# A change to a kernel

A Trainium2 kernel in raw Bass. Each change is traced through the code before it is run; then its result is given, and at the end why.

## The inputs

From the reference program:

~~~python
kernel_name = 'mk_cond_resid_d2_seqx_r2_25264b'
_drawn_inputs = setup_inputs
def setup_inputs(seed: int=0):
    np.random.seed(seed)
    _w = jnp.asarray
    def _rec_inputs():
        import jax
        import jax.numpy as jnp
        _rk = jax.random.key(seed)
        x = -7.109e-05 + 0.9999 * jax.random.normal(jax.random.fold_in(_rk, 1), (32, 512, 512), jnp.float32)
        _lenS = 512 - jax.random.randint(jax.random.fold_in(_rk, 7), (32,), 0, max(1, 512 // 4) + 1, jnp.int32)
        _lenS2 = 512 - jax.random.randint(jax.random.fold_in(_rk, 8), (32,), 0, max(1, 512 // 4) + 1, jnp.int32)
        itok_B_0_8 = jax.random.randint(jax.random.fold_in(_rk, 11), (32,), 0, 9, jnp.int32)
        itok_B_0_30 = jax.random.randint(jax.random.fold_in(_rk, 12), (32,), 0, 31, jnp.int32)
        return (x, itok_B_0_8, itok_B_0_30)
    x, itok_B_0_8, itok_B_0_30 = _rec_inputs()
    def _L0_cond_setup():
        import jax, jax.numpy as jnp
        import numpy as np
        LN_EPS = 1e-05
        key = jax.random.key(seed)
        ks = jax.random.split(key, 8)
        B, S, H, A, L = (32, 1024, 512, 128, 10)
        return {'hidden_states': jax.random.normal(ks[0], (B, S, H), dtype=jnp.float32), 'language_ids': jax.random.randint(ks[1], (B,), 0, L, dtype=jnp.int64), 'W1': jax.random.normal(ks[2], (L, H, A), dtype=jnp.float32) * (1.0 / np.sqrt(H)), 'b1': jnp.zeros((L, A), dtype=jnp.float32), 'W2': jax.random.normal(ks[3], (L, A, H), dtype=jnp.float32) * (1.0 / np.sqrt(A)), 'b2': jnp.zeros((L, H), dtype=jnp.float32), 'gamma': jnp.ones((L, H), dtype=jnp.float32), 'beta': jnp.zeros((L, H), dtype=jnp.float32)}
    _L0_cond_all = _L0_cond_setup()
    _L0_cond_in = {k: v for k, v in _L0_cond_all.items() if k in ('W1', 'b1', 'W2', 'b2', 'gamma', 'beta')}
    del _L0_cond_all
    def _L1_cond_setup():
        import jax, jax.numpy as jnp
        import numpy as np
        C, I, O = (32, 512, 512)
        B, T = (64, 256)
        key = jax.random.key(seed)
        kx, kc, kw, kb = jax.random.split(key, 4)
        x = jax.random.normal(kx, (B, T, I), dtype=jnp.float32)
        cat_ids = jax.random.randint(kc, (B,), 0, C)
        W = 0.02 * jax.random.normal(kw, (C, I, O), dtype=jnp.float32)
        b = jnp.zeros((C, O), dtype=jnp.float32)
        return {'x': x, 'cat_ids': cat_ids, 'W': W, 'b': b}
    _L1_cond_all = _L1_cond_setup()
    _L1_cond_in = {k: v for k, v in _L1_cond_all.items() if k in ('W', 'b')}
    del _L1_cond_all
    return {'x': x, 'itok_B_0_8': itok_B_0_8, 'itok_B_0_30': itok_B_0_30, 'L0_cond_W1': _L0_cond_in['W1'], 'L0_cond_b1': _L0_cond_in['b1'], 'L0_cond_W2': _L0_cond_in['W2'], 'L0_cond_b2': _L0_cond_in['b2'], 'L0_cond_gamma': _L0_cond_in['gamma'], 'L0_cond_beta': _L0_cond_in['beta'], 'L1_cond_W': _L1_cond_in['W'], 'L1_cond_b': _L1_cond_in['b']}
def setup_inputs(seed=0):
    import zlib
    import numpy as np
    out = dict(_drawn_inputs(seed))
    spreads = {'L0_cond_b1': (0.0, 0.1),
     'L0_cond_b2': (0.0, 0.1),
     'L0_cond_gamma': (1.0, 0.2),
     'L0_cond_beta': (0.0, 0.1),
     'L1_cond_b': (0.0, 0.1)}
    factors = {}
    for name, (base, spread) in spreads.items():
        noise = np.random.default_rng([zlib.crc32(name.encode()), seed]).standard_normal(out[name].shape)
        drawn = base * np.exp(spread * noise) if base else spread * noise
        out[name] = jnp.asarray(drawn.astype(out[name].dtype))
    for name, factor in factors.items():
        out[name] = (out[name] * factor).astype(out[name].dtype)
    return out
~~~

## The kernel

This version passes the check below. Parts that the changes do not touch are left out, as marked.

~~~python
import concourse.bass as bass
from concourse import mybir
from contextlib import ExitStack
class Step:
    def __init__(self, h, p):
        self.h, self.p = h, p
    def sample(self, back):
        return 2 * self.h + (self.p - back)
    def pairs(self, back):
        return self.h + (self.p - back) // 2
    def count(self, per, back, more):
        return (2 * per) * self.h + (per * (self.p - back) + more)
    def since(self, k):
        return 2 * self.h + self.p >= k if isinstance(self.h, int) else k <= 2
def adapter_then_conditional_linear(nc, x, lang_ids, cat_ids, W1, b1, W2, b2, gamma, beta, W, b, out):
    F32 = mybir.dt.float32
    F32R = mybir.dt.float32r
    I32 = mybir.dt.int32
    ALU = mybir.AluOpType
    ACT = mybir.ActivationFunctionType
    S, T, H = x.shape
    L, _, A = W1.shape
    G = W.shape[0]
    P = 128
    NT = T // P
    NC = H // P
    NP = 2 * NC + 1
    EPS = 1e-5
    assert A == P and NT == 4 and NC == 4 and S % 2 == 0
    NQ, SQ = 4, 32
    NB = T // SQ
    x_rows = x.rearrange("s (t p) h -> s p t h", p=P)
# ... lines 33 to 36 left out
    def quad(n):
        return slice(n * SQ, (n + 1) * SQ)
    ctx = ExitStack()
    with ctx:
        def sb(name, shape, dt=F32):
            return ctx.enter_context(nc.sbuf_tensor(name, shape, dt))
        def bank(name):
            return ctx.enter_context(nc.psum_tensor(name, [P, 512], F32))
        def sem(name):
            return ctx.enter_context(nc.semaphore(name))
        x_tok = [sb(f"x_tok{i}", [P, NT, H]) for i in range(2)]
        w1_raw = [sb(f"w1_raw{i}", [P, NC, A]) for i in range(2)]
        w2_raw = [sb(f"w2_raw{i}", [P, H]) for i in range(2)]
        w_raw = [sb(f"w_raw{i}", [P, NC, H]) for i in range(2)]
        b2_bc = [sb(f"b2_bc{i}", [P, H]) for i in range(2)]
        b_bc = [sb(f"b_bc{i}", [P, H]) for i in range(2)]
        params = [sb(f"params{i}", [P, NP]) for i in range(2)]
        x_quad = [sb(f"x_quad{i}", [P, NB, NC * SQ]) for i in range(2)]
        xT = [sb(f"xT{i}", [P, NC, T]) for i in range(2)]
        w2_hi = [sb(f"w2_hi{i}", [P, H], F32R) for i in range(2)]
        w2_lo = [sb(f"w2_lo{i}", [P, H], F32R) for i in range(2)]
        hT_hi = sb("hT_hi", [P, T], F32R)
# ... lines 59 to 73 left out
        out_half = [sb(f"out_half{i}", [P, NT // 2, H]) for i in range(2)]
# ... lines 75 to 83 left out
        d_bank = [bank(f"d_bank{i}") for i in range(2)]
        o_bank = [bank(f"o_bank{i}") for i in range(2)]
# ... lines 86 to 88 left out
        def norm_bank(k, c):
            return y_bank[c - 2] if c >= 2 and not k.since(2) else n_bank[c % 2]
        def by_chunk(k):
            return k.since(2) and not (isinstance(k.h, int) and k.h == S // 2)
        def down_bank(t):
            return [d_bank[1], *y_bank, d_bank[0]][t]
        lang_in = sem("lang_in")
        cat_in = sem("cat_in")
        rows_in = sem("rows_in")
        first_x_in = sem("first_x_in")
        first_b1_in = sem("first_b1_in")
        xq_in = [sem(f"xq_in{i}") for i in range(2)]
        x_in = [sem(f"x_in{i}") for i in range(2)]
        w1_in = [sem(f"w1_in{i}") for i in range(2)]
        w2_in = [sem(f"w2_in{i}") for i in range(2)]
        b2_in = [sem(f"b2_in{i}") for i in range(2)]
        params_in = [sem(f"params_in{i}") for i in range(2)]
        w_in = [sem(f"w_in{i}") for i in range(2)]
        b_in = [sem(f"b_in{i}") for i in range(2)]
# ... lines 108 to 111 left out
        down_done = sem("down_done")
# ... lines 113 to 118 left out
        relu_done = sem("relu_done")
# ... lines 120 to 124 left out
        xT_done = sem("xT_done")
        x1_done = sem("x1_done")
# ... lines 127 to 136 left out
        diag_done = sem("diag_done")
        x_b2_done = sem("x_b2_done")
        w_lo_done = sem("w_lo_done")
        OUT_CREDIT = 2
        STORE_CREDIT = 16
        block = ctx.enter_context(nc.Block())
        @block.sync
        def _(sp):
            def sample_id(which, s, count):
                return sp.value_load(ids[0:1, which, bass.ds(s, 1)], min_val=0, max_val=count - 1)
            def load_x_quads(s, p):
                for n in (0, 1):
                    sp.dma_start(x_quad[p][quad(n), :, :],
                                 x_quads[bass.ds(s, 1), n].rearrange("o j b f -> j (o b) f")
                                 ).then_inc(xq_in[p], 16)
            def load_x(s, p):
                sp.dma_start(x_tok[p][:, :, :], x_rows[bass.ds(s, 1)].rearrange("o p t h -> p (o t) h")
                             ).then_inc(x_in[p], 16)
# ... lines 155 to 169 left out
            def load_b(g, p):
                sp.dma_start(b_bc[p][:, :], b[bass.ds(g, 1)].to_broadcast([P, H])).then_inc(b_in[p], 16)
            def store(k, back, half, lo=0, hi=2):
                sp.wait_ge(out_done, k.count(NT, back, 2 * half + hi + OUT_CREDIT))
                dst = out_rows[bass.ds(k.sample(back), 1)].rearrange("o p t h -> p (o t) h")
                sp.dma_start(dst[:, 2 * half + lo:2 * half + hi, :], out_half[half][:, lo:hi, :]
                             ).then_inc(stored[half], 16)
            def step(h, p, loads=True, w_load=True, turn=True, linear=True):
                k, q = Step(h, p), 1 - p
                if loads:
                    lang = sample_id(0, k.sample(-1), L)
                if w_load:
                    cat_w = sample_id(1, k.sample(0), G)
                if turn:
                    cat_b = sample_id(1, k.sample(1), G)
                if loads:
                    sp.wait_ge(xT_done, k.count(NC, 0, 0))
                    load_x_quads(k.sample(-1), q)
                    sp.wait_ge(y_done, k.count(NT, 0, 0))
                    load_w2(lang, q)
                if w_load:
                    if k.since(2):
                        sp.wait_ge(w_lo_done, k.count(NC, 1, 0))
                    load_w(cat_w, p)
                if loads:
# ... lines 195 to 197 left out
                if turn:
                    if k.since(2):
                        sp.wait_ge(out_done, k.count(NT, 2, OUT_CREDIT))
                    load_b(cat_b, q)
                if linear:
                    store(k, 2, 0)
                if loads:
                    sp.wait_ge(x1_lo_done, k.count(NC, 0, 0))
                    load_params(lang, q)
                if linear:
# ... lines 208 to 226 left out
            sp.dma_start(params[0][:, 0:2 * NC],
                         param_table[:, bass.ds(lang0, 1), 0:2 * NC].rearrange("p o n -> p (o n)")
                         ).then_inc(params_in[0], 16)
            load_params(lang1, 1)
            step(0, 1, linear=False)
            with sp.Fori(1, S // 2 - 1) as h:
                step(h, 0)
                step(h, 1)
            step(S // 2 - 1, 0)
            step(S // 2 - 1, 1, loads=False)
            step(S // 2, 0, loads=False, w_load=False)
            last = Step(S // 2, 1)
            store(last, 2, 0)
            store(last, 2, 1, 0, 1)
            store(last, 2, 1, 1, 2)
            sp.wait_ge(stored[0], 16 * S + STORE_CREDIT)
            sp.wait_ge(stored[1], 16 * (S + 1) + STORE_CREDIT)
        @block.gpsimd
        def _(pool):
# ... lines 246 to 250 left out
            def low_w2(p, count):
                pool.wait_ge(w2_hi_done, count)
                pool.tensor_tensor(w2_lo[p][:, :], w2_raw[p][:, :], w2_hi[p][:, :].bitcast(F32),
                                   ALU.subtract).then_inc(w2_lo_done, 1)
            def step(h, p, adapter=True, turn=True, follow=True):
                k, q = Step(h, p), 1 - p
                def plus_identity():
                    pool.wait_ge(w_in[q], 16 * k.pairs(1) + 16)
                    raw = w_raw[q][:, :, :]
                    blocks = bass.AP(raw.tensor, raw.offset, [[NC * H, P], [H + 1, NC], [NC, P]])
# ... lines 261 to 263 left out
                def plus_b2(t):
                    if t == 0:
                        pool.wait_ge(x_in[p], 16 * k.pairs(0) + 16)
                        pool.wait_ge(b2_in[p], 16 * k.pairs(0) + 16)
                        if not k.since(2):
                            pool.wait_ge(first_xT_turned, k.count(NC, 0, NC))
                    pool.tensor_tensor(x_tok[p][:, t, :], x_tok[p][:, t, :], b2_bc[p][:, :],
                                       ALU.add).then_inc(x_b2_done, 1)
                def low_w(c):
                    if c % 2 == 0:
                        pool.wait_ge(w_hi_done, k.count(2, 1, c // 2 + 1))
                    pool.tensor_tensor(w_lo[q][:, c, :], w_raw[q][:, c, :],
                                       w_hi[q][:, c, :].bitcast(F32), ALU.subtract).then_inc(w_lo_done, 1)
# ... lines 277 to 288 left out
                else:
# ... lines 290 to 292 left out
                        plus_b2(0)
                        plus_b2(1)
                    if turn:
                        for c in range(NC):
                            low_w(c)
                    if adapter:
                        plus_b2(2)
                        plus_b2(3)
                if follow:
                    low_w2(q, k.count(1, -1, 1))
            pool.wait_ge(ident_done, 3)
            step(0, 0, turn=False, follow=False)
            step(0, 1)
            with pool.Fori(1, S // 2 - 1) as h:
                step(h, 0)
                step(h, 1)
            step(S // 2 - 1, 0)
            step(S // 2 - 1, 1, follow=False)
            step(S // 2, 0, adapter=False, follow=False)
        @block.scalar
        def _(act):
            def high_w2(p, pairs, k=None):
                act.wait_ge(w2_in[p], 16 * pairs + 16)
                if k is not None and k.since(1):
                    act.wait_ge(down_done, k.count(NT, 0, 0))
                act.activation(w2_hi[p][:, :], w2_raw[p][:, :], ACT.Copy).then_inc(w2_hi_done, 1)
            def high_w2_of_next(k):
                high_w2(1 - k.p, k.pairs(-1), k)
            def normalise(k, t):
                if t == 0:
                    act.wait_ge(rstd_done, k.count(1, 0, 0))
                    if k.since(2):
                        act.wait_ge(nT_done, k.count(NC, 1, 0))
                dst, src = norm[:, t, :], y[:, t, :]
                if by_chunk(k):
                    dst, src = (dst.rearrange("p (c f) -> p c f", c=NC), src.rearrange("p (f c) -> p c f", c=NC))
                act.activation(dst, src, ACT.Identity, scale=rstd[:, t:t + 1],
                               bias=neg_mean_rstd[:, t:t + 1]).then_inc(norm_done, 1)
            def high_w(k, c):
                q = 1 - k.p
                if c == 0:
                    if k.since(2):
                        act.wait_ge(out_done, k.count(NT, 2, OUT_CREDIT))
                    act.wait_ge(diag_done, k.count(1, 0, 0))
                act.activation(w_hi[q][:, c:c + 2, :], w_raw[q][:, c:c + 2, :], ACT.Copy).then_inc(w_hi_done, 1)
            def high_x1(k, c):
                q = 1 - k.p
                if c == 0:
                    act.wait_ge(params_in[q], 16 * k.pairs(1) + 16)
                act.wait_ge(x1_done, k.count(NC, 1, c + 1))
                act.activation(x1T_hi[q][:, c, :], norm_bank(k, c)[:, :], ACT.Identity,
                               bias=params[q][:, NC + c:NC + c + 1]).then_inc(x1_hi_done, 1)
            def relu(k):
                act.wait_ge(up_done, k.count(1, 0, 1))
                if k.since(1):
                    act.wait_ge(params_in[k.p], 16 * k.pairs(0) + 16)
                else:
                    act.wait_ge(first_b1_in, 16)
                act.activation(d_bank[0][:, :], d_bank[0][:, :], ACT.Relu,
                               bias=params[k.p][:, 2 * NC:NP]).then_inc(relu_done, 1)
                act.wait_ge(relu_done, k.count(1, 0, 1))
                act.activation(hT_hi[:, :], d_bank[0][:, :], ACT.Copy).then_inc(h_hi_done, 1)
            def square(k, t):
                act.wait_ge(y_done, k.count(NT, 0, t + 1))
                act.wait_ge(mean_done, k.count(NT, 0, t + 1))
                act.activation(squares[:, t, :], y[:, t, :], ACT.Square, bias=neg_mean[:, t:t + 1],
                               accum_out=sq_sum[:, t:t + 1]).then_inc(sq_done, 1)
            def deviation(k):
                act.wait_ge(sq_done, k.count(NT, 0, NT))
                act.activation(std[:, :], sq_sum[:, :], ACT.Sqrt, scale=1.0 / H,
                               bias=eps[:, 0:1]).then_inc(std_done, 1)
            def step(h, p, adapter=True, follow=True):
                k = Step(h, p)
                high_w(k, 0)
                for t in range(NT):
                    normalise(k, t)
                high_w(k, 2)
                if follow:
                    load_next_x_quads(k)
                if adapter:
                    relu(k)
                high_x1(k, 0)
                high_x1(k, 1)
                if follow:
                    high_w2_of_next(k)
                if adapter:
                    square(k, 0)
                    square(k, 1)
                    square(k, 2)
                high_x1(k, 2)
                high_x1(k, 3)
                if adapter:
                    square(k, 3)
                    deviation(k)
            def load_x_quads(s, p):
                for n in (2, 3):
                    act.dma_start(x_quad[p][quad(n), :, :],
                                  x_quads[bass.ds(s, 1), n].rearrange("o j b f -> j (o b) f")
                                  ).then_inc(xq_in[p], 16)
            def load_next_x_quads(k):
                act.wait_ge(xT_done, k.count(NC, 0, 0))
                load_x_quads(k.sample(-1), 1 - k.p)
            act.dma_start(x_tok[0][:, 2:4, :], x_rows[0, :, 2:4, :]).then_inc(x_in[0], 16)
            act.dma_start(param_rows[:, 0:H], gamma).then_inc(rows_in, 16)
            act.dma_start(param_rows[:, H:2 * H], beta).then_inc(rows_in, 16)
# ... lines 398 to 401 left out
            def copy_first_xT(p, c):
                act.wait_ge(first_xT_turned, NC * p + c + 1)
                act.activation(xT[p][:, c, :], first_xT_bank(c)[:, :], ACT.Copy).then_inc(xT_done, 1)
            for c in range(NC):
                copy_first_xT(0, c)
            high_w2(0, 0)
            relu(k0)
            load_next_x_quads(k1)
            copy_first_xT(1, 0)
            copy_first_xT(1, 1)
            high_w(k1, 0)
# ... lines 413 to 427 left out
            high_x1(k1, 3)
            deviation(k1)
            high_w2_of_next(k1)
            with act.Fori(1, S // 2 - 1) as h:
                step(h, 0)
                step(h, 1)
            step(S // 2 - 1, 0)
            step(S // 2 - 1, 1, follow=False)
            step(S // 2, 0, adapter=False, follow=False)
        @block.vector
        def _(dve):
            STATS = 5
# ... lines 440 to 444 left out
                dve.wait_ge(table_turned, 1)
                dve.tensor_copy(param_table[:, :, :], d_bank[1][:, 0:NP * L].rearrange("p (n l) -> p l n", l=L)
                                ).then_inc(table_done, 1)
            def turn_x(k, c):
                p = k.p % 2
                if c == 0:
                    dve.wait_ge(xq_in[p], 16 * NQ * k.pairs(0))
                dve.transpose(xT[p][:, c, :].rearrange("p (b j) -> p b j", j=SQ),
                              x_quad[p][:, :, c::NC]).then_inc(xT_done, 1)
            def low_h(k):
                dve.wait_ge(h_hi_done, k.count(1, 0, 1))
                dve.tensor_tensor(hT_lo[:, :], d_bank[0][:, :], hT_hi[:, :].bitcast(F32),
                                  ALU.subtract).then_inc(h_lo_done, 1)
            def y_tile(k, t):
                dve.wait_ge(down_done, k.count(NT, 0, t + 1))
                dve.wait_ge(x_b2_done, k.count(NT, 0, t + 1))
                if k.since(1) and not k.since(2):
                    dve.wait_ge(norm_done, t + 1)
                dve.scalar_tensor_tensor(y[:, t, :], down_bank(t)[:, :], 1.0, x_tok[k.p][:, t, :],
                                         ALU.mult, ALU.add, accum_out=y_sum[:, t:t + 1]
                                         ).then_inc(y_done, 1)
            def mean(k, t):
# ... lines 467 to 469 left out
            def y_pair(k, i):
                if i == 0 and k.since(2):
                    dve.wait_ge(norm_done, k.count(NT, 0, 0))
                y_tile(k, 2 * i)
                y_tile(k, 2 * i + 1)
                mean(k, 2 * i)
                mean(k, 2 * i + 1)
            def variance(k):
                dve.tensor_scalar(neg_mean_copy, y_sum[:, :], -1.0 / H, None, ALU.mult).then_inc(stat_done, 1)
                dve.wait_ge(sq_done, k.count(NT, 0, NT))
                dve.tensor_scalar(var_eps, sq_sum[:, :], 1.0 / H, EPS, ALU.mult, ALU.add).then_inc(stat_done, 1)
            def inverse_deviation(k):
                dve.wait_ge(std_done, k.count(1, 0, 1))
                dve.reciprocal(r0[:, :], std[:, :]).then_inc(stat_done, 1)
                dve.wait_ge(stat_done, k.count(STATS, 0, 3))
                dve.scalar_tensor_tensor(newton, r0[:, :], -0.5, var_eps, ALU.mult, ALU.mult).then_inc(stat_done, 1)
                dve.wait_ge(stat_done, k.count(STATS, 0, 4))
                dve.tensor_tensor(newton2, newton, r0[:, :], ALU.mult).then_inc(stat_done, 1)
                dve.wait_ge(stat_done, k.count(STATS, 0, 5))
                dve.scalar_tensor_tensor(rstd[:, :], newton2, 1.5, r0[:, :], ALU.add, ALU.mult
                                         ).then_inc(rstd_only_done, 1)
                dve.wait_ge(rstd_only_done, k.count(1, 0, 1))
                dve.tensor_tensor(neg_mean_rstd[:, :], neg_mean_copy, rstd[:, :], ALU.mult
                                         ).then_inc(rstd_done, 1)
            def x1(k, c):
                q = 1 - k.p
                if c == 0:
                    dve.wait_ge(params_in[q], 16 * k.pairs(1) + 16)
                dve.wait_ge(nT_done, k.count(NC, 1, c + 1))
                dve.scalar_tensor_tensor(norm_bank(k, c)[:, :], norm_bank(k, c)[:, :], params[q][:, c:c + 1],
                                         xT[q][:, c, :], ALU.mult, ALU.add).then_inc(x1_done, 1)
            def low_x1(k, c):
                q = 1 - k.p
                dve.wait_ge(x1_hi_done, k.count(NC, 1, c + 1))
                dve.scalar_tensor_tensor(x1T_lo[q][:, c, :], norm_bank(k, c)[:, :],
                                         params[q][:, NC + c:NC + c + 1], x1T_hi[q][:, c, :].bitcast(F32),
                                         ALU.add, ALU.subtract).then_inc(x1_lo_done, 1)
            def output(k, t):
                dve.wait_ge(linear_done, k.count(NT, 2, t + 1))
                if t == 0:
                    dve.wait_ge(b_in[k.p], 16 * k.pairs(2) + 16)
                if t % 2 == 0:
                    dve.wait_ge(stored[t // 2], k.count(16, 2, STORE_CREDIT))
                dve.tensor_tensor(out_half[t // 2][:, t % 2, :], o_bank[t % 2][:, :], b_bc[k.p][:, :],
                                  ALU.add).then_inc(out_done, 1)
            def step(h, p, adapter=True):
                k = Step(h, p)
                if adapter:
                    turn_x(k, 0)
                    turn_x(k, 1)
                output(k, 0)
                if adapter:
                    turn_x(k, 2)
                    turn_x(k, 3)
                output(k, 1)
                x1(k, 0)
                if adapter:
                    low_h(k)
                x1(k, 1)
                low_x1(k, 0)
                low_x1(k, 1)
                output(k, 2)
                if adapter:
                    y_pair(k, 0)
                    y_pair(k, 1)
                x1(k, 2)
                x1(k, 3)
                low_x1(k, 2)
                low_x1(k, 3)
                output(k, 3)
                if adapter:
                    variance(k)
                    inverse_deviation(k)
# ... lines 543 to 551 left out
            for c in (2, 3):
                dve.wait_ge(first_xT_turned, NC + c + 1)
                dve.tensor_copy(xT[1][:, c, :], first_xT_bank(c)[:, :]).then_inc(xT_done, 1)
            variance(k0)
            inverse_deviation(k0)
            low_h(k1)
            y_pair(k1, 0)
            y_pair(k1, 1)
            x1(k1, 0)
            x1(k1, 1)
# ... lines 562 to 564 left out
            x1(k1, 3)
            low_x1(k1, 2)
            low_x1(k1, 3)
            variance(k1)
            inverse_deviation(k1)
            with dve.Fori(1, S // 2) as h:
                step(h, 0)
                step(h, 1)
            step(S // 2, 0, adapter=False)
            for t in range(NT):
                output(Step(S // 2, 1), t)
        @block.tensor
        def _(pe):
            def split_product(acc, lhs_hi, lhs_lo, rhs_hi, rhs_lo, first, last):
                pe.matmul(acc, lhs_hi, rhs_hi, start=first, stop=False)
                pe.matmul(acc, lhs_hi, rhs_lo, start=False, stop=False)
                return pe.matmul(acc, lhs_lo, rhs_hi, start=False, stop=last)
# ... lines 582 to 584 left out
            def turn_norm(k, c):
                if c == 0:
                    pe.wait_ge(norm_done, k.count(NT, 0, 0))
                if k.since(2):
                    pe.wait_ge(x1_lo_done, k.count(NC, 1, c - 1))
                elif c >= 2:
                    pe.wait_ge(y_done, NT + c)
                for t in range(NT):
                    ins = pe.transpose(norm_bank(k, c)[:, t * P:(t + 1) * P],
                                       norm[:, t, c * P:(c + 1) * P] if by_chunk(k) else norm[:, t, c::NC],
                                       ident[:, :])
                ins.then_inc(nT_done, 1)
            def up(k):
                pe.wait_ge(w1_in[k.p], 16 * k.pairs(0) + 16)
                if k.since(1):
                    pe.wait_ge(y_done, k.count(NT, 0, 0))
                for c in range(NC):
                    pe.wait_ge(xT_done, k.count(NC, 0, c + 1))
                    ins = pe.matmul(d_bank[0][:, :], w1_raw[k.p][:, c, :], xT[k.p][:, c, :],
                                    start=c == 0, stop=c == NC - 1)
                ins.then_inc(up_done, 1)
            def down(k):
                pe.wait_ge(h_lo_done, k.count(1, 0, 1))
                pe.wait_ge(w2_lo_done, k.count(1, 0, 1))
                for t in range(NT):
                    tokens = slice(t * P, (t + 1) * P)
                    split_product(down_bank(t)[:, :], hT_hi[:, tokens], hT_lo[:, tokens],
                                  w2_hi[k.p][:, :], w2_lo[k.p][:, :], True, True).then_inc(down_done, 1)
            def linear_tile(k, t):
                p = k.p
                pe.wait_ge(out_done, k.count(NT, 2, t - 1 + OUT_CREDIT))
                tokens = slice(t * P, (t + 1) * P)
                for c in range(NC):
                    if t == 0:
                        pe.wait_ge(w_lo_done, k.count(NC, 2, c + 1))
                        pe.wait_ge(x1_lo_done, k.count(NC, 2, c + 1))
                    ins = split_product(o_bank[t % 2][:, :], x1T_hi[p][:, c, tokens], x1T_lo[p][:, c, tokens],
                                        w_hi[p][:, c, :], w_lo[p][:, c, :], c == 0, c == NC - 1)
                ins.then_inc(linear_done, 1)
            def step(h, p):
                k = Step(h, p)
                linear_tile(k, 0)
                linear_tile(k, 1)
                up(k)
                turn_norm(k, 0)
                turn_norm(k, 1)
                linear_tile(k, 2)
                down(k)
                turn_norm(k, 2)
                turn_norm(k, 3)
                linear_tile(k, 3)
# ... lines 636 to 674 left out
            for c in range(NC):
                turn_norm(k1, c)
            keep_clock(12, o_bank[1])
            with pe.Fori(1, S // 2) as h:
                step(h, 0)
                step(h, 1)
            k = Step(S // 2, 0)
            linear_tile(k, 0)
            linear_tile(k, 1)
            turn_norm(k, 0)
# ... lines 685 to 687 left out
            turn_norm(k, 3)
            linear_tile(k, 3)
            for t in range(NT):
                linear_tile(Step(S // 2, 1), t)
_INS = ["x", "itok_B_0_8", "itok_B_0_30", "L0_cond_W1", "L0_cond_b1", "L0_cond_W2", "L0_cond_b2",
        "L0_cond_gamma", "L0_cond_beta", "L1_cond_W", "L1_cond_b"]
def kernel(**inputs):
# ... lines 695 to 700 left out
    for name in _INS:
        a = _np.ascontiguousarray(inputs[name])
        arrays[f"in_{name}"] = a
        args.append(nc.dram_tensor(f"in_{name}", a.shape, _mybir.dt.from_np(a.dtype), kind="ExternalInput").ap())
    shape = inputs["x"].shape
    args.append(nc.dram_tensor("out", shape, _mybir.dt.float32, kind="ExternalOutput").ap())
# ... lines 707 to 710 left out
~~~

## The check

Each version is built for the chip and then run in the instruction-level simulator with its race detector on. The run must end, and the outputs must be finite and agree with the reference within bounds. A version can fail by a data race, a semaphore race, a deadlock, NaN or inf, wrong values, a read of memory that it has not written, or a refusal by the build. The simulator fills memory that was never written with NaN and refuses most reads of bytes that still belong to an earlier tile.

## Change 1, to the kernel above

~~~diff
--- before.py
+++ after.py
@@ -1,17 +1,21 @@
 import concourse.bass as bass
 from concourse import mybir
 from contextlib import ExitStack
+ROUND = 6
 class Step:
     def __init__(self, h, p):
         self.h, self.p = h, p
+        self.b, self.x = p % 2, p % 3
     def sample(self, back):
-        return 2 * self.h + (self.p - back)
+        return ROUND * self.h + (self.p - back)
     def pairs(self, back):
-        return self.h + (self.p - back) // 2
+        return ROUND // 2 * self.h + (self.p - back) // 2
     def count(self, per, back, more):
-        return (2 * per) * self.h + (per * (self.p - back) + more)
+        return (ROUND * per) * self.h + (per * (self.p - back) + more)
     def since(self, k):
-        return 2 * self.h + self.p >= k if isinstance(self.h, int) else k <= 2
+        return ROUND * self.h + self.p >= k if isinstance(self.h, int) else k <= 2
+    def last(self, s):
+        return isinstance(self.h, int) and ROUND * self.h + self.p == s
 def adapter_then_conditional_linear(nc, x, lang_ids, cat_ids, W1, b1, W2, b2, gamma, beta, W, b, out):
     F32 = mybir.dt.float32
     F32R = mybir.dt.float32r
@@ -25,8 +29,9 @@
     NT = T // P
     NC = H // P
     NP = 2 * NC + 1
+    NS = 2
     EPS = 1e-5
-    assert A == P and NT == 4 and NC == 4 and S % 2 == 0
+    assert A == P and NT == 4 and NC == 4 and S % ROUND == 2 and S > 2 * ROUND
     NQ, SQ = 4, 32
     NB = T // SQ
     x_rows = x.rearrange("s (t p) h -> s p t h", p=P)
@@ -51,8 +56,12 @@
         b2_bc = [sb(f"b2_bc{i}", [P, H]) for i in range(2)]
         b_bc = [sb(f"b_bc{i}", [P, H]) for i in range(2)]
         params = [sb(f"params{i}", [P, NP]) for i in range(2)]
-        x_quad = [sb(f"x_quad{i}", [P, NB, NC * SQ]) for i in range(2)]
-        xT = [sb(f"xT{i}", [P, NC, T]) for i in range(2)]
+        x_quad = sb("x_quad", [P, NB, NC * SQ])
+        xT = [sb(f"xT{i}", [P, NC, T]) for i in range(3)]
+        xs_hi = sb("xs_hi", [P, NS, T], F32R)
+        xs_lo = sb("xs_lo", [P, NS, T], F32R)
+        w1_hi = sb("w1_hi", [P, NS, A], F32R)
+        w1_lo = sb("w1_lo", [P, NS, A], F32R)
         w2_hi = [sb(f"w2_hi{i}", [P, H], F32R) for i in range(2)]
         w2_lo = [sb(f"w2_lo{i}", [P, H], F32R) for i in range(2)]
         hT_hi = sb("hT_hi", [P, T], F32R)
@@ -89,7 +98,7 @@
         def norm_bank(k, c):
             return y_bank[c - 2] if c >= 2 and not k.since(2) else n_bank[c % 2]
         def by_chunk(k):
-            return k.since(2) and not (isinstance(k.h, int) and k.h == S // 2)
+            return k.since(2) and not k.last(S)
         def down_bank(t):
             return [d_bank[1], *y_bank, d_bank[0]][t]
         lang_in = sem("lang_in")
@@ -97,7 +106,7 @@
         rows_in = sem("rows_in")
         first_x_in = sem("first_x_in")
         first_b1_in = sem("first_b1_in")
-        xq_in = [sem(f"xq_in{i}") for i in range(2)]
+        xq_in = sem("xq_in")
         x_in = [sem(f"x_in{i}") for i in range(2)]
         w1_in = [sem(f"w1_in{i}") for i in range(2)]
         w2_in = [sem(f"w2_in{i}") for i in range(2)]
@@ -137,6 +146,10 @@
         diag_done = sem("diag_done")
         x_b2_done = sem("x_b2_done")
         w_lo_done = sem("w_lo_done")
+        w1_hi_done = sem("w1_hi_done")
+        xs_hi_done = sem("xs_hi_done")
+        w1_lo_done = sem("w1_lo_done")
+        xs_lo_done = sem("xs_lo_done")
         OUT_CREDIT = 2
         STORE_CREDIT = 16
         block = ctx.enter_context(nc.Block())
@@ -144,11 +157,11 @@
         def _(sp):
             def sample_id(which, s, count):
                 return sp.value_load(ids[0:1, which, bass.ds(s, 1)], min_val=0, max_val=count - 1)
-            def load_x_quads(s, p):
+            def load_x_quads(s):
                 for n in (0, 1):
-                    sp.dma_start(x_quad[p][quad(n), :, :],
+                    sp.dma_start(x_quad[quad(n), :, :],
                                  x_quads[bass.ds(s, 1), n].rearrange("o j b f -> j (o b) f")
-                                 ).then_inc(xq_in[p], 16)
+                                 ).then_inc(xq_in, 16)
             def load_x(s, p):
                 sp.dma_start(x_tok[p][:, :, :], x_rows[bass.ds(s, 1)].rearrange("o p t h -> p (o t) h")
                              ).then_inc(x_in[p], 16)
@@ -174,8 +187,9 @@
                 dst = out_rows[bass.ds(k.sample(back), 1)].rearrange("o p t h -> p (o t) h")
                 sp.dma_start(dst[:, 2 * half + lo:2 * half + hi, :], out_half[half][:, lo:hi, :]
                              ).then_inc(stored[half], 16)
-            def step(h, p, loads=True, w_load=True, turn=True, linear=True):
-                k, q = Step(h, p), 1 - p
+            def step(h, p, quads=True, loads=True, w_load=True, turn=True, linear=True):
+                k = Step(h, p)
+                p, q = k.b, 1 - k.b
                 if loads:
                     lang = sample_id(0, k.sample(-1), L)
                 if w_load:
@@ -183,8 +197,6 @@
                 if turn:
                     cat_b = sample_id(1, k.sample(1), G)
                 if loads:
-                    sp.wait_ge(xT_done, k.count(NC, 0, 0))
-                    load_x_quads(k.sample(-1), q)
                     sp.wait_ge(y_done, k.count(NT, 0, 0))
                     load_w2(lang, q)
                 if w_load:
@@ -199,6 +211,9 @@
                     if k.since(2):
                         sp.wait_ge(out_done, k.count(NT, 2, OUT_CREDIT))
                     load_b(cat_b, q)
+                if quads:
+                    sp.wait_ge(xT_done, k.count(NC, 0, 2 * NC))
+                    load_x_quads(k.sample(-2))
                 if linear:
                     store(k, 2, 0)
                 if loads:
@@ -228,14 +243,18 @@
                          param_table[:, bass.ds(lang0, 1), 0:2 * NC].rearrange("p o n -> p (o n)")
                          ).then_inc(params_in[0], 16)
             load_params(lang1, 1)
+            load_x_quads(2)
             step(0, 1, linear=False)
-            with sp.Fori(1, S // 2 - 1) as h:
-                step(h, 0)
-                step(h, 1)
-            step(S // 2 - 1, 0)
-            step(S // 2 - 1, 1, loads=False)
-            step(S // 2, 0, loads=False, w_load=False)
-            last = Step(S // 2, 1)
+            for p in range(2, 2 + ROUND):
+                step(0, p)
+            with sp.Fori(1, S // ROUND - 1) as h:
+                for p in range(2, 2 + ROUND):
+                    step(h, p)
+            for p in range(2, 2 + ROUND):
+                s = S - ROUND + p - 2
+                step(S // ROUND - 1, p, quads=s + 2 < S, loads=s + 1 < S)
+            step(S // ROUND, 2, quads=False, loads=False, w_load=False)
+            last = Step(S // ROUND, 3)
             store(last, 2, 0)
             store(last, 2, 1, 0, 1)
             store(last, 2, 1, 1, 2)
@@ -252,8 +271,18 @@
                 pool.wait_ge(w2_hi_done, count)
                 pool.tensor_tensor(w2_lo[p][:, :], w2_raw[p][:, :], w2_hi[p][:, :].bitcast(F32),
                                    ALU.subtract).then_inc(w2_lo_done, 1)
+            def low_w1(k):
+                pool.wait_ge(w1_hi_done, k.count(1, 1, 0))
+                pool.tensor_tensor(w1_lo[:, :, :], w1_raw[1 - k.b][:, 0:NS, :], w1_hi[:, :, :].bitcast(F32),
+                                   ALU.subtract).then_inc(w1_lo_done, 1)
+            def low_xs(k):
+                pool.wait_ge(xs_hi_done, k.count(1, 1, 0))
+                for c in range(NS):
+                    pool.tensor_tensor(xs_lo[:, c, :], xT[(k.x + 1) % 3][:, c, :], xs_hi[:, c, :].bitcast(F32),
+                                       ALU.subtract).then_inc(xs_lo_done, 1)
             def step(h, p, adapter=True, turn=True, follow=True):
-                k, q = Step(h, p), 1 - p
+                k = Step(h, p)
+                p, q = k.b, 1 - k.b
                 def plus_identity():
                     pool.wait_ge(w_in[q], 16 * k.pairs(1) + 16)
                     raw = w_raw[q][:, :, :]
@@ -293,22 +322,30 @@
                         plus_b2(0)
                         plus_b2(1)
                     if turn:
-                        for c in range(NC):
-                            low_w(c)
+                        low_w(0)
+                        low_w(1)
                     if adapter:
                         plus_b2(2)
                         plus_b2(3)
+                    if turn:
+                        low_w(2)
+                        low_w(3)
                 if follow:
                     low_w2(q, k.count(1, -1, 1))
+                    if k.since(1):
+                        low_w1(k)
+                        low_xs(k)
             pool.wait_ge(ident_done, 3)
             step(0, 0, turn=False, follow=False)
             step(0, 1)
-            with pool.Fori(1, S // 2 - 1) as h:
-                step(h, 0)
-                step(h, 1)
-            step(S // 2 - 1, 0)
-            step(S // 2 - 1, 1, follow=False)
-            step(S // 2, 0, adapter=False, follow=False)
+            for p in range(2, 2 + ROUND):
+                step(0, p)
+            with pool.Fori(1, S // ROUND - 1) as h:
+                for p in range(2, 2 + ROUND):
+                    step(h, p)
+            for p in range(2, 2 + ROUND):
+                step(S // ROUND - 1, p, follow=S - ROUND + p - 1 < S)
+            step(S // ROUND, 2, adapter=False, follow=False)
         @block.scalar
         def _(act):
             def high_w2(p, pairs, k=None):
@@ -317,7 +354,7 @@
                     act.wait_ge(down_done, k.count(NT, 0, 0))
                 act.activation(w2_hi[p][:, :], w2_raw[p][:, :], ACT.Copy).then_inc(w2_hi_done, 1)
             def high_w2_of_next(k):
-                high_w2(1 - k.p, k.pairs(-1), k)
+                high_w2(1 - k.b, k.pairs(-1), k)
             def normalise(k, t):
                 if t == 0:
                     act.wait_ge(rstd_done, k.count(1, 0, 0))
@@ -329,14 +366,14 @@
                 act.activation(dst, src, ACT.Identity, scale=rstd[:, t:t + 1],
                                bias=neg_mean_rstd[:, t:t + 1]).then_inc(norm_done, 1)
             def high_w(k, c):
-                q = 1 - k.p
+                q = 1 - k.b
                 if c == 0:
                     if k.since(2):
                         act.wait_ge(out_done, k.count(NT, 2, OUT_CREDIT))
                     act.wait_ge(diag_done, k.count(1, 0, 0))
                 act.activation(w_hi[q][:, c:c + 2, :], w_raw[q][:, c:c + 2, :], ACT.Copy).then_inc(w_hi_done, 1)
             def high_x1(k, c):
-                q = 1 - k.p
+                q = 1 - k.b
                 if c == 0:
                     act.wait_ge(params_in[q], 16 * k.pairs(1) + 16)
                 act.wait_ge(x1_done, k.count(NC, 1, c + 1))
@@ -345,11 +382,11 @@
             def relu(k):
                 act.wait_ge(up_done, k.count(1, 0, 1))
                 if k.since(1):
-                    act.wait_ge(params_in[k.p], 16 * k.pairs(0) + 16)
+                    act.wait_ge(params_in[k.b], 16 * k.pairs(0) + 16)
                 else:
                     act.wait_ge(first_b1_in, 16)
                 act.activation(d_bank[0][:, :], d_bank[0][:, :], ACT.Relu,
-                               bias=params[k.p][:, 2 * NC:NP]).then_inc(relu_done, 1)
+                               bias=params[k.b][:, 2 * NC:NP]).then_inc(relu_done, 1)
                 act.wait_ge(relu_done, k.count(1, 0, 1))
                 act.activation(hT_hi[:, :], d_bank[0][:, :], ACT.Copy).then_inc(h_hi_done, 1)
             def square(k, t):
@@ -361,20 +398,27 @@
                 act.wait_ge(sq_done, k.count(NT, 0, NT))
                 act.activation(std[:, :], sq_sum[:, :], ACT.Sqrt, scale=1.0 / H,
                                bias=eps[:, 0:1]).then_inc(std_done, 1)
+            def high_w1_of_next(k):
+                act.wait_ge(w1_in[1 - k.b], 16 * k.pairs(-1) + 16)
+                act.activation(w1_hi[:, :, :], w1_raw[1 - k.b][:, 0:NS, :], ACT.Copy).then_inc(w1_hi_done, 1)
+            def high_xs_of_next(k):
+                act.wait_ge(xT_done, k.count(NC, 0, NC + NS))
+                act.activation(xs_hi[:, :, :], xT[(k.x + 1) % 3][:, 0:NS, :], ACT.Copy).then_inc(xs_hi_done, 1)
             def step(h, p, adapter=True, follow=True):
                 k = Step(h, p)
                 high_w(k, 0)
                 for t in range(NT):
                     normalise(k, t)
                 high_w(k, 2)
-                if follow:
-                    load_next_x_quads(k)
                 if adapter:
                     relu(k)
+                if follow and not k.last(S - 2):
+                    load_next_x_quads(k)
                 high_x1(k, 0)
                 high_x1(k, 1)
                 if follow:
                     high_w2_of_next(k)
+                    high_w1_of_next(k)
                 if adapter:
                     square(k, 0)
                     square(k, 1)
@@ -384,14 +428,16 @@
                 if adapter:
                     square(k, 3)
                     deviation(k)
-            def load_x_quads(s, p):
+                if follow:
+                    high_xs_of_next(k)
+            def load_x_quads(s):
                 for n in (2, 3):
-                    act.dma_start(x_quad[p][quad(n), :, :],
+                    act.dma_start(x_quad[quad(n), :, :],
                                   x_quads[bass.ds(s, 1), n].rearrange("o j b f -> j (o b) f")
-                                  ).then_inc(xq_in[p], 16)
+                                  ).then_inc(xq_in, 16)
             def load_next_x_quads(k):
-                act.wait_ge(xT_done, k.count(NC, 0, 0))
-                load_x_quads(k.sample(-1), 1 - k.p)
+                act.wait_ge(xT_done, k.count(NC, 0, 2 * NC))
+                load_x_quads(k.sample(-2))
             act.dma_start(x_tok[0][:, 2:4, :], x_rows[0, :, 2:4, :]).then_inc(x_in[0], 16)
             act.dma_start(param_rows[:, 0:H], gamma).then_inc(rows_in, 16)
             act.dma_start(param_rows[:, H:2 * H], beta).then_inc(rows_in, 16)
@@ -406,7 +452,7 @@
                 copy_first_xT(0, c)
             high_w2(0, 0)
             relu(k0)
-            load_next_x_quads(k1)
+            load_x_quads(2)
             copy_first_xT(1, 0)
             copy_first_xT(1, 1)
             high_w(k1, 0)
@@ -428,12 +474,17 @@
             high_x1(k1, 3)
             deviation(k1)
             high_w2_of_next(k1)
-            with act.Fori(1, S // 2 - 1) as h:
-                step(h, 0)
-                step(h, 1)
-            step(S // 2 - 1, 0)
-            step(S // 2 - 1, 1, follow=False)
-            step(S // 2, 0, adapter=False, follow=False)
+            load_next_x_quads(k1)
+            high_w1_of_next(k1)
+            high_xs_of_next(k1)
+            for p in range(2, 2 + ROUND):
+                step(0, p)
+            with act.Fori(1, S // ROUND - 1) as h:
+                for p in range(2, 2 + ROUND):
+                    step(h, p)
+            for p in range(2, 2 + ROUND):
+                step(S // ROUND - 1, p, follow=S - ROUND + p - 1 < S)
+            step(S // ROUND, 2, adapter=False, follow=False)
         @block.vector
         def _(dve):
             STATS = 5
@@ -445,12 +496,11 @@
                 dve.wait_ge(table_turned, 1)
                 dve.tensor_copy(param_table[:, :, :], d_bank[1][:, 0:NP * L].rearrange("p (n l) -> p l n", l=L)
                                 ).then_inc(table_done, 1)
-            def turn_x(k, c):
-                p = k.p % 2
+            def turn_next_x(k, c):
                 if c == 0:
-                    dve.wait_ge(xq_in[p], 16 * NQ * k.pairs(0))
-                dve.transpose(xT[p][:, c, :].rearrange("p (b j) -> p b j", j=SQ),
-                              x_quad[p][:, :, c::NC]).then_inc(xT_done, 1)
+                    dve.wait_ge(xq_in, k.count(16 * NQ, 0, 0))
+                dve.transpose(xT[(k.x + 1) % 3][:, c, :].rearrange("p (b j) -> p b j", j=SQ),
+                              x_quad[:, :, c::NC]).then_inc(xT_done, 1)
             def low_h(k):
                 dve.wait_ge(h_hi_done, k.count(1, 0, 1))
                 dve.tensor_tensor(hT_lo[:, :], d_bank[0][:, :], hT_hi[:, :].bitcast(F32),
@@ -460,7 +510,7 @@
                 dve.wait_ge(x_b2_done, k.count(NT, 0, t + 1))
                 if k.since(1) and not k.since(2):
                     dve.wait_ge(norm_done, t + 1)
-                dve.scalar_tensor_tensor(y[:, t, :], down_bank(t)[:, :], 1.0, x_tok[k.p][:, t, :],
+                dve.scalar_tensor_tensor(y[:, t, :], down_bank(t)[:, :], 1.0, x_tok[k.b][:, t, :],
                                          ALU.mult, ALU.add, accum_out=y_sum[:, t:t + 1]
                                          ).then_inc(y_done, 1)
             def mean(k, t):
@@ -492,14 +542,14 @@
                 dve.tensor_tensor(neg_mean_rstd[:, :], neg_mean_copy, rstd[:, :], ALU.mult
                                          ).then_inc(rstd_done, 1)
             def x1(k, c):
-                q = 1 - k.p
+                q = 1 - k.b
                 if c == 0:
                     dve.wait_ge(params_in[q], 16 * k.pairs(1) + 16)
                 dve.wait_ge(nT_done, k.count(NC, 1, c + 1))
                 dve.scalar_tensor_tensor(norm_bank(k, c)[:, :], norm_bank(k, c)[:, :], params[q][:, c:c + 1],
-                                         xT[q][:, c, :], ALU.mult, ALU.add).then_inc(x1_done, 1)
+                                         xT[(k.x + 2) % 3][:, c, :], ALU.mult, ALU.add).then_inc(x1_done, 1)
             def low_x1(k, c):
-                q = 1 - k.p
+                q = 1 - k.b
                 dve.wait_ge(x1_hi_done, k.count(NC, 1, c + 1))
                 dve.scalar_tensor_tensor(x1T_lo[q][:, c, :], norm_bank(k, c)[:, :],
                                          params[q][:, NC + c:NC + c + 1], x1T_hi[q][:, c, :].bitcast(F32),
@@ -507,20 +557,20 @@
             def output(k, t):
                 dve.wait_ge(linear_done, k.count(NT, 2, t + 1))
                 if t == 0:
-                    dve.wait_ge(b_in[k.p], 16 * k.pairs(2) + 16)
+                    dve.wait_ge(b_in[k.b], 16 * k.pairs(2) + 16)
                 if t % 2 == 0:
                     dve.wait_ge(stored[t // 2], k.count(16, 2, STORE_CREDIT))
-                dve.tensor_tensor(out_half[t // 2][:, t % 2, :], o_bank[t % 2][:, :], b_bc[k.p][:, :],
+                dve.tensor_tensor(out_half[t // 2][:, t % 2, :], o_bank[t % 2][:, :], b_bc[k.b][:, :],
                                   ALU.add).then_inc(out_done, 1)
-            def step(h, p, adapter=True):
+            def step(h, p, adapter=True, follow=True):
                 k = Step(h, p)
-                if adapter:
-                    turn_x(k, 0)
-                    turn_x(k, 1)
+                if follow:
+                    turn_next_x(k, 0)
+                    turn_next_x(k, 1)
                 output(k, 0)
-                if adapter:
-                    turn_x(k, 2)
-                    turn_x(k, 3)
+                if follow:
+                    turn_next_x(k, 2)
+                    turn_next_x(k, 3)
                 output(k, 1)
                 x1(k, 0)
                 if adapter:
@@ -555,6 +605,7 @@
             variance(k0)
             inverse_deviation(k0)
             low_h(k1)
+            turn_next_x(k1, 0)
             y_pair(k1, 0)
             y_pair(k1, 1)
             x1(k1, 0)
@@ -565,14 +616,21 @@
             x1(k1, 3)
             low_x1(k1, 2)
             low_x1(k1, 3)
+            turn_next_x(k1, 1)
             variance(k1)
             inverse_deviation(k1)
-            with dve.Fori(1, S // 2) as h:
-                step(h, 0)
-                step(h, 1)
-            step(S // 2, 0, adapter=False)
+            turn_next_x(k1, 2)
+            turn_next_x(k1, 3)
+            for p in range(2, 2 + ROUND):
+                step(0, p)
+            with dve.Fori(1, S // ROUND - 1) as h:
+                for p in range(2, 2 + ROUND):
+                    step(h, p)
+            for p in range(2, 2 + ROUND):
+                step(S // ROUND - 1, p, follow=S - ROUND + p - 1 < S)
+            step(S // ROUND, 2, adapter=False, follow=False)
             for t in range(NT):
-                output(Step(S // 2, 1), t)
+                output(Step(S // ROUND, 3), t)
         @block.tensor
         def _(pe):
             def split_product(acc, lhs_hi, lhs_lo, rhs_hi, rhs_lo, first, last):
@@ -595,13 +653,19 @@
                                        ident[:, :])
                 ins.then_inc(nT_done, 1)
             def up(k):
-                pe.wait_ge(w1_in[k.p], 16 * k.pairs(0) + 16)
+                acc, parts = d_bank[0][:, :], NS if k.since(2) else 0
+                pe.wait_ge(w1_in[k.b], 16 * k.pairs(0) + 16)
                 if k.since(1):
                     pe.wait_ge(y_done, k.count(NT, 0, 0))
-                for c in range(NC):
+                for c in range(parts, NC):
                     pe.wait_ge(xT_done, k.count(NC, 0, c + 1))
-                    ins = pe.matmul(d_bank[0][:, :], w1_raw[k.p][:, c, :], xT[k.p][:, c, :],
-                                    start=c == 0, stop=c == NC - 1)
+                    ins = pe.matmul(acc, w1_raw[k.b][:, c, :], xT[k.x][:, c, :], start=c == parts, stop=c == NC - 1 and not parts)
+                if parts:
+                    pe.wait_ge(w1_lo_done, k.count(1, 2, 1))
+                for c in range(parts):
+                    pe.wait_ge(xs_lo_done, k.count(NS, 2, c + 1))
+                    ins = split_product(acc, w1_hi[:, c, :], w1_lo[:, c, :], xs_hi[:, c, :], xs_lo[:, c, :],
+                                        False, c == parts - 1)
                 ins.then_inc(up_done, 1)
             def down(k):
                 pe.wait_ge(h_lo_done, k.count(1, 0, 1))
@@ -609,9 +673,9 @@
                 for t in range(NT):
                     tokens = slice(t * P, (t + 1) * P)
                     split_product(down_bank(t)[:, :], hT_hi[:, tokens], hT_lo[:, tokens],
-                                  w2_hi[k.p][:, :], w2_lo[k.p][:, :], True, True).then_inc(down_done, 1)
+                                  w2_hi[k.b][:, :], w2_lo[k.b][:, :], True, True).then_inc(down_done, 1)
             def linear_tile(k, t):
-                p = k.p
+                p = k.b
                 pe.wait_ge(out_done, k.count(NT, 2, t - 1 + OUT_CREDIT))
                 tokens = slice(t * P, (t + 1) * P)
                 for c in range(NC):
@@ -675,10 +739,12 @@
             for c in range(NC):
                 turn_norm(k1, c)
             keep_clock(12, o_bank[1])
-            with pe.Fori(1, S // 2) as h:
-                step(h, 0)
-                step(h, 1)
-            k = Step(S // 2, 0)
+            for p in range(2, 2 + ROUND):
+                step(0, p)
+            with pe.Fori(1, S // ROUND) as h:
+                for p in range(2, 2 + ROUND):
+                    step(h, p)
+            k = Step(S // ROUND, 2)
             linear_tile(k, 0)
             linear_tile(k, 1)
             turn_norm(k, 0)
@@ -688,7 +754,7 @@
             turn_norm(k, 3)
             linear_tile(k, 3)
             for t in range(NT):
-                linear_tile(Step(S // 2, 1), t)
+                linear_tile(Step(S // ROUND, 3), t)
 _INS = ["x", "itok_B_0_8", "itok_B_0_30", "L0_cond_W1", "L0_cond_b1", "L0_cond_W2", "L0_cond_b2",
         "L0_cond_gamma", "L0_cond_beta", "L1_cond_W", "L1_cond_b"]
 def kernel(**inputs):
~~~

### Trace

1. The hunks in order.
   - `Step`: `ROUND = 6`, with `b = p % 2` and `x = p % 3`. `sample`, `pairs`, `count` and `since` are rescaled and `last` is new.
   - Constants: `NS = 2` and an assert on `S % ROUND`.
   - SBUF: one `x_quad` and three `xT`, plus new `xs_hi`, `xs_lo`, `w1_hi`, `w1_lo` of type F32R.
   - `by_chunk` uses `last(S)`.
   - Semaphores: one `xq_in`, plus `w1_hi_done`, `xs_hi_done`, `w1_lo_done`, `xs_lo_done`.
   - sync: the quad load moves to two samples ahead and the loops are re-cut.
   - gpsimd: `low_w1` and `low_xs` are new, and `low_w(2)`, `low_w(3)` move after `plus_b2(3)`.
   - scalar: `high_w1_of_next` and `high_xs_of_next` are new, and the quad load moves behind `relu`.
   - vector: `turn_x` becomes `turn_next_x`, one sample ahead.
   - tensor: `up` takes chunks 2 and 3 from raw and chunks 0 and 1 from split parts. Loops are re-cut.

2. Do the rescaled loops still visit every sample? S = 32, so `S % 6` = 2 and 32 > 12. `step(0, 2..7)` covers samples 2 to 7, `Fori(1, 4)` covers 8 to 25, `step(4, 2..7)` covers 26 to 31, `step(5, 2)` is 32 and `Step(5, 3)` is 33. tensor runs `Fori(1, 5)`, which is 8 to 31, then 32 and 33. Since 6 is divisible by 2 and 3, `b` and `x` are the sample's residues. `pairs` is 3h + (p − back)//2, the floor of half the sample. On sync, `s = S - ROUND + p - 2` is 24 + p, the true sample, so quads stop after step 29 and loads after step 30. These hold.

3. Space: `x_quad` gives back 8 KiB. The third `xT` adds 8, `xs_*` adds 8 and `w1_*` adds 2, a net growth of 10 KiB per partition. Several declarations are left out, so the total cannot be formed.

4. Does one `x_quad` survive? `load_x_quads(2)` on sync and scalar raises `xq_in` by 4 × 16 = 64. `turn_next_x(k1, 0)` waits for `k.count(16 * NQ, 0, 0)` = 64 and turns sample 2 into `xT[2]`. The next load waits for `xT_done >= k.count(NC, 0, 2 * NC)`, which at k = 1 is 12: 8 first copies plus 4 turns. So sample 3 lands after all four turns of sample 2. At k = 8 the turn waits for 512 and the load for 40, which is 4 × (samples 0 to 9). Only the full sum can meet each wait, because the next load is held back until the turn is over.

5. Could `turn_next_x(k1, 0)` raise `xT_done` among scalar's first copies? It follows `low_h(k1)`, which needs `h_hi_done` 2. That comes from scalar's `relu(k1)`, which waits for `up(k1)`. That product's waits need `xT_done` up to 8, so the first eight increments are in.

6. `xT` reuse: `turn_next_x(k)` writes slot (k + 1) % 3, last holding sample k − 2. `x1(k)` reads `(k.x + 2) % 3`, the slot of sample k − 1. At k = 2: the write goes to slot 0 and the read to slot 1. The rotation is sound.

7. Who writes `w1_hi` first? The first call is scalar's `high_w1_of_next(k1)`, for sample 2, giving `w1_hi_done` = 1. Each step k then writes sample k + 1 and raises the count to k. The readers: `up(k)` waits for `w1_lo_done >= k.count(1, 2, 1)` = k − 1, which for k = 2 is 1. So `low_w1(k)` is meant to give increment k, from `w1_hi` number k.

8. What does `low_w1` wait for? `pool.wait_ge(w1_hi_done, k.count(1, 1, 0))` evaluates to 1·(k − 1) + 0 = k − 1. At k = 1 that is 0, met at once. At k = 2 it is 1, the copy for sample 2, while sample 3's is wanted. At k = 10 it is 9 where 10 is wanted. The wait is one increment short on every trip.

9. Does anything else order it? Just before on the pool queue, `low_w2(q, k.count(1, -1, 1))` waits for `w2_hi_done` k + 2, raised by `high_w2_of_next(k)`. On scalar that stands before `high_w1_of_next(k)`: in `step` the two are adjacent, and at k1 `load_next_x_quads(k1)` with its wait for `xT_done` 12 lies between. So pool is released by the instruction before the `w1_hi` write, and nothing holds it until that write ends. Pool itself has no wait on `w1_in`; that wait is only inside `high_w1_of_next`. So `w1_raw[1 - k.b][:, 0:NS, :]` is also read without order against the DMA bringing in W1 of sample k + 1.

10. At k1, then: pool finishes `low_w2(0, 3)` and reads `w1_raw[0]` and `w1_hi`. Scalar still waits for `xT_done` 12, which vector gives after `inverse_deviation(k1)` and two more turns. `w1_hi` has no write yet at that time. The read and scalar's later write have no edge between them. The Trainium skill says engines run independently and meet only through semaphores, so this is an unordered pair.

11. `low_xs` has the same count: `xs_hi_done >= k.count(1, 1, 0)` = k − 1, while scalar's `high_xs_of_next(k)` gives number k at the end of its step. At k1 it is 0, so pool may read `xs_hi` before the copy and chunk 1 of `xT[2]` before its turn. In a later step it subtracts the previous sample's `xs_hi`. It is the same fault on a second buffer, met just after.

12. Would the other new edges hold? scalar's overwrite of `w1_hi` in step k follows `relu(k)`, which waits for `up(k)`, the last reader. The `xs_lo` overwrite follows `w2_hi_done` k + 2, which is also behind `relu(k)`. `load_w1`'s own line is left out, but sync has first waited for `y_done` 4k, which is behind `up(k - 1)`. In `up`, chunk 2 has `start` true, chunk 3 leaves the group open, and the split products use `start=False` and stop on the last: one accumulation in one bank.

13. Weighing: loops, quad ring and `xT` ring close. The two new pool waits are one short on every trip. The first victim is `low_w1(k1)`, whose `w1_raw[0]` read is unordered with the W1 DMA and whose `w1_hi` read is unordered with scalar's copy. The report could also come as a read of unwritten `w1_hi`, or NaN from it. As the missing order is certain on every schedule and the race detector is on, the forecast is a data race.

Verdict before the run: it fails with a data race (chance of passing: 4 in 100).

### Result

The version failed with a data race.

~~~text
RaceCondition: Single-core race (core 0)
READ(w1_raw0) without proper synchronization with prior op WRITE(w1_raw0) that updates w1_in0 to 32, but this READ only waited on w1_in0 >= 16. The prior op is SDMA packets on HWDGE queue of SP (qSPDynamicHW) engines 0,1,2,3,4,5,6,7,8,9,10,11,12,13,14,15 (#20 on engine 0).
Prior Instruction I-178 :  SP DMACopy out=[dt.float32@w1_raw0_set:[[512, 128], [1, 512]], R64[SP_bcreg0_lo:SP_bcreg0_hi]] in=[dt.float32@in_L0_cond_W1_set:R[SP_tmp_164][[512, 128], [1, 512]], R64[SP_bcreg0_lo:SP_bcreg0_hi]] queue=qSPDynamicHW mode=Copy oob_is_err=True cce_op=AluOpType.bypass single_packet=False ant_dge_precooked=True  update:S[w1_in0]+=16
Current Instruction I-1643 :  PL TensorTensor wait:S[w1_hi_done]>=0 out=[dt.float32r@w1_lo_set:[[256, 128], [1, 256]]] in=[dt.float32@w1_raw0_set:[[512, 128], [1, 256]], dt.float32@w1_hi_set:[[256, 128], [1, 256]]] op=AluOpType.subtract  update:S[w1_lo_done]++1
~~~

## Trying a fix

Steps 8 and 9 found it. In I-1643 of PL, `w1_hi_done>=0` is `k.count(1, 1, 0)` at k = 1, so `w1_raw0` is read knowing only `w1_in0 >= 16`, not SP's 32. The waits need `k.count(1, 0, 0)`; step 11's `low_xs` shares the slip.

~~~diff
--- before.py
+++ after.py
@@ -273,9 +273,9 @@
                                    ALU.subtract).then_inc(w2_lo_done, 1)
             def low_w1(k):
-                pool.wait_ge(w1_hi_done, k.count(1, 1, 0))
+                pool.wait_ge(w1_hi_done, k.count(1, 0, 0))
                 pool.tensor_tensor(w1_lo[:, :, :], w1_raw[1 - k.b][:, 0:NS, :], w1_hi[:, :, :].bitcast(F32),
                                    ALU.subtract).then_inc(w1_lo_done, 1)
             def low_xs(k):
-                pool.wait_ge(xs_hi_done, k.count(1, 1, 0))
+                pool.wait_ge(xs_hi_done, k.count(1, 0, 0))
                 for c in range(NS):
                     pool.tensor_tensor(xs_lo[:, c, :], xT[(k.x + 1) % 3][:, c, :], xs_hi[:, c, :].bitcast(F32),
~~~

Number k of `w1_hi_done` follows scalar's wait for `w1_in`, which at k = 1 is 32, and number k of `xs_hi_done` follows the two turns. Both are also behind `relu(k)`, so `up(k)` has left `w1_lo` and `xs_lo`. Pool now waits longer, but scalar's step k needs nothing from pool's next step, so no cycle appears. The remaining risk is a second fault, hidden until now, in the loops or left-out lines. Chance of passing: 85 in 100.

The patched version passed the check.

The run confirms both patched waits together; neither was tested alone, and the patched version was not run on a chip. It cures the fault, since each wait now counts the copy that its subtraction reads. It gives up the overlap of pool's reads with scalar's copies and with the W1 load, which was the fault, and keeps the split product.

## Why change 1 failed

A reader must be ordered after the write that it reads; here that takes a wait, direct or handed on, that counts the producer's increment for the same sample. A wait on scalar's copy hands on what scalar waited for, the W1 load included. The Trainium skill's DMA page says that only the full increment means all data landed, and its overview that engines meet only through semaphores.

Before the change only tensor's `up` read these weights, behind its own `w1_in` wait. A chip could subtract old or partly landed weights, or an old `w1_hi`; that harm was not run.

The trace in hindsight. Steps 8 and 9 decided it: the short count and the `w1_raw` read unordered with the W1 DMA, the pair that the run reported.

Step 9 is too narrow where it says the `w1_in` wait "is only inside `high_w1_of_next`": tensor's `up` of sample k + 1 has the same wait, but nothing that pool waits for before its read follows it.

Step 12's order for the W1 load rests on the left-out `load_w1` line.

Step 11's second fault, on `xs_hi_done`, was not reached in the failing run. The patched version mends it by the same change of count.

Step 3's space doubt is settled: the build went through.

To carry over. When a helper that prepares the next sample is added, put the first trip's number into its wait and compare it with the producer's increment for that same sample; a wait for 0 orders nothing, including the DMA that the producer waited for.
